# A change to a kernel

A Trainium2 kernel in raw Bass. Each change is traced through the code before it is run; then its result is given, and at the end why.

## The kernel

This version passes the check below. Parts that the changes do not touch are left out, as marked.

~~~python
from contextlib import ExitStack
import concourse.bass as bass
from concourse import mybir
F32 = mybir.dt.float32
I32 = mybir.dt.int32
BF16 = mybir.dt.bfloat16
F16 = mybir.dt.float16
F32R = mybir.dt.float32r
ALU = mybir.AluOpType
ACT = mybir.ActivationFunctionType
AX = mybir.AxisListType
ds = bass.ds
P = 128
N, D = 6250, 256
NT = -(-N // P)
NP = NT * P
# ... lines 17 to 26 left out
GW = GT * P
HW = GW // 2
U = 4
S = 4
SU = S * U
AHEAD = SU - U
V = 8
LAYERS = 5
# ... lines 35 to 40 left out
START = 1
TW = D + 4
AW = HEADS + HX
TRI = 3 * HEADS
GAW = AW + TRI // 2
def chunks_of(edges):
    most = (edges + NT * (P - 1)) // P
    return -(-most // SU) * SU
NC1 = chunks_of(E1)
NC2 = chunks_of(E2)
FIRST_A, CUTS_A, DVE_A, DVE_C = 160, (48, 176), 27, 24
# ... lines 52 to 58 stand in the diff
KEYS = NT + HK
LQ = -(-(-(-(E1 - HW_N * E1 // NT) // P) + 1) // SU) * SU
LIGHT = (LQ - 1) * P
HEAVY = E1 - LIGHT
HQ = -(-(HEAVY // P + 1) // SU) * SU
NQ = LQ + HQ
LP = -(-(LQ + NT - 1) // SU) * SU
HP = -(-(-(-HEAVY // P) + HK - 1) // SU) * SU
NPR = LP + HP
assert NQ % SU == 0 and LP == LQ + NT - 1 and HEAVY <= HW_N * E1 // NT and NPR <= 1024 and HP < 512
PAIR_ROW, PAIR_SLOT, PAIR_LAND, PAIR_FREE = 32, NPR, 2 * NPR, 2 * NPR + NPR // U
PAIR_HEAVY, PAIR_END = PAIR_FREE + NQ // U, PAIR_FREE + NQ // U + HW_N
# ... lines 71 to 82 left out
class Chain:
    def __init__(self, eng, sem, base=0):
        self.eng, self.sem, self.n = eng, sem, base
    def __call__(self, ins, wait=True):
        self.n = self.n + 1
        ins.then_inc(self.sem, 1)
        if wait:
            self.eng.wait_ge(self.sem, START + self.n)
def hold(eng):
    eng.nop(nofuse=True)
# ... lines 93 to 108 left out
class Sort:
    def __init__(self, sp, sh, T, nchunks, key, rec, row, cw, one, cuts=(), keys=NT, win=None,
                 by_dve=None):
# ... lines 112 to 125 left out
        self.after = sp.sb("after", [lanes, nchunks])
# ... lines 127 to 133 left out
        self.link, self.summed, self.turned = sp.sem("link"), sp.sem("summed"), sp.sem("turned")
# ... lines 135 to 143 left out
    def dve_keys(self, nc, dve):
        link = Chain(dve, self.link)
# ... lines 146 to 162 left out
    def act(self, nc, act):
        act.wait_ge(self.keyed, START + 1)
        spare = [r.bitcast(BF16)[:, 0:self.T] for r in self.rank]
        for n in range(self.by_act + 2):
            if n > 1:
                act.wait_ge(self.summing, START + n - 1)
            nc.scalar.activation(spare[n % 2], self.by16, ACT.Relu, bias=self.sh.below_key[:, ds(self.by_dve + n, 1)],
                                 scale=1.0, accum_out=self.above[:, ds(n, 1)]).then_inc(self.summing, 1)
    def dve_places(self, nc, dve):
        sh, parts, before, keys = self.sh, self.parts, self.begun_at, self.by_dve
        found = [m.bitcast(BF16)[:, 0:self.T] for m in self.mask]
        def counted(w, j):
            dve.wait_ge(self.link, START + before + w - 1)
            nc.vector.tensor_scalar(found[j], self.by16, sh.wincol[0:parts, ds(w, 1)], 0.0, ALU.is_equal, ALU.add,
                                    accum_out=self.count[:, ds(w, 1)]).then_inc(self.link, 1)
# ... lines 178 to 180 left out
        link, keys = Chain(dve, self.link, before + keys), self.keys
# ... lines 182 to 194 left out
        for part, (t0, t1) in enumerate(zip(self.cuts, self.cuts[1:])):
# ... lines 196 to 205 left out
    def _tables(self, nc, dve, link):
# ... lines 207 to 211 left out
        for n, b in enumerate(range(0, self.nchunks, 512)):
# ... lines 213 to 216 left out
    def _place(self, nc, dve, link, t0, t1, more):
        sh, parts, n_t, before = self.sh, self.parts, t1 - t0, link.n
        win, pos, keys = self.by16[:, t0:t1], self.pos[:, t0:t1], self.keys
        mask, rank = [m[:, t0:t1] for m in self.mask], [r[:, t0:t1] for r in self.rank]
        per = 4 if more else 3
        def placed(w, n):
            done = before + w * per
            for j in range(n):
                dve.wait_ge(self.link, START + done - n + 1 + j)
                nc.vector.tensor_scalar(mask[j], win, sh.wincol[0:parts, ds(w + j, 1)], None,
                                        ALU.is_equal).then_inc(self.link, 1)
            for j in range(n):
                dve.wait_ge(self.link, START + done + 1 + j)
                hold(dve)
                nc.vector.tensor_tensor_scan(rank[j], self.one.to_broadcast([parts, n_t]),
                                             mask[j], self.start[0:parts, ds(w + j, 1)], ALU.mult,
# ... lines 233 to 237 left out
            for j in range(n if more else 0):
                dve.wait_ge(self.link, START + done + n + j + 1)
                hold(dve)
                nc.vector.tensor_copy(self.start[0:parts, ds(w + j, 1)],
# ... lines 242 to 244 left out
        dve.wait_ge(self.link, START + before + keys * per)
        link = Chain(dve, self.link, before + keys * per)
# ... lines 247 to 273 left out
class PackedSort(Sort):
    def __init__(self, sp, sh, T, key, rec, row, one, rows, srcs, win):
# ... lines 276 to 281 left out
        self.heavy_at, self.heavy_end = tables[:, PAIR_HEAVY:PAIR_HEAVY + HW_N], tables[:, PAIR_END:PAIR_END + HK]
# ... lines 283 to 285 left out
        self.marks, self.cum, self.low = sp.sb("marks", [P, 3, keys]), sp.sb("cum", [P, keys]), sp.sb("low", [P, keys])
        self.cols, self.split = sp.sb("cols", [HK, 6]), [sp.sb(f"split{n}", [k, P]) for n, k in enumerate((NT, HK))]
# ... lines 288 to 294 left out
        self.total, self.before = sp.sb("total", [P, 1]), self.sums[:, self.spare + 8:self.spare + 9]
        self.at, self.over = sp.sb("at", [P, HW_N]), sp.sb("over", [P, HW_N])
        self.totalled, self.ranked = sp.sem("totalled"), sp.sem("ranked")
    PARTS = ((0, NT, 0, LP, 0, LQ), (NT, KEYS, LP, NPR, LQ, NQ))
# ... lines 299 to 301 left out
    def _mark(self, nc, dve, link):
# ... lines 303 to 310 left out
        link(nc.vector.tensor_tensor(self.within, self.upto[:, HW_N:HW_N + NT], self.upto[:, 0:NT], ALU.subtract))
# ... lines 312 to 316 left out
        link(nc.vector.tensor_scalar(self.at, sh.wincol[:, 0:HW_N], sh.first[:, 0:1], None, ALU.add))
# ... lines 318 to 324 left out
        link(nc.vector.tensor_scalar(cand, away, float(HW_N), None, ALU.is_lt))
# ... lines 326 to 340 left out
    def _tables(self, nc, dve, link):
        sh, keys, row = self.sh, self.keys, slice(PAIR_ROW, PAIR_ROW + 1)
        ends = self.ends[:, 1:keys + 1]
        last, cut, begin = (self.marks[:, n, :] for n in range(3))
# ... lines 345 to 364 left out
        for n, (k0, k1, p0, p1, c0, c1) in enumerate(self.PARTS):
# ... lines 366 to 407 left out
        nc.tensor.matmul(self.before, self.sh.below, self.total, start=True, stop=True).then_inc(self.ranked, 1)
# ... lines 409 to 426 left out
        for n, (k0, k1, _, _, c0, c1) in enumerate(self.PARTS):
# ... lines 428 to 430 left out
    def __init__(self, sp, T, row, rec, table, last_lanes=P):
        self.T, self.row, self.rec, self.table, self.last_lanes = T, row, rec, table, last_lanes
# ... lines 433 to 454 left out
def numbers_of(nc, engine, table, at, n, high):
    return nc.values_load_multi_w_load_instructions(
        table[0:1, ds(at, n)], engines=[engine], min_val=0, max_val=high,
        skip_runtime_bounds_check_because="PackedSort makes it from counts of windows and chunks")[1]
class Gather:
    def __init__(self, sp, nchunks, nodes, table, width, place=True):
        self.table, self.width = table, width
# ... lines 462 to 470 left out
    def _fetch(self, nc, i, s):
        for u in range(U):
            c = i * SU + s * U + u
            nc.gpsimd.indirect_dma_start(
                out=self.rows[s][:, u, :], out_offset=None, in_=self.table,
                in_offset=bass.IndirectOffsetOnAxis(ap=self.nodes(c), axis=0)).then_inc(self.here[s], 16)
class Aggregate:
    def __init__(self, sp, sh, g, edges, cw, agg, agge=None, place=True, by=None):
# ... lines 479 to 504 left out
    def _matrices(self, nc, dve, it, i, s, edge_terms):
        dve.wait_ge(self.g.used, START + it * SU + s * U)
        hold(dve)
        for u in range(U):
            c = i * SU + s * U + u
            place, weight = self.edges[:, ds(c, 1), 1], self.edges[:, ds(c, 1), 2]
            ins = nc.vector.tensor_scalar(self.hot[s][:, u, :], self.sh.iota, place, weight, ALU.is_equal, ALU.mult)
        ins.then_inc(self.hot_ready, 1)
    def _sums(self, nc, dve, it, i, s, edge_terms):
        for u, w in enumerate(windows_of(nc, mybir.EngineType.DVE, self.cw, i * SU + s * U, U)):
            dve.wait_ge(self.g.used, START + it * SU + (s * U + u + 1 + AHEAD))
            dve.wait_ge(self.added[(u - 1) % U], START + it * S + s + (u > 0))
            to = self.agg[:, :, ds(w * P, P)]
            prod = self.bank[u][:, 0:D].rearrange("p (f n) -> p f n", f=FB)
            nc.vector.tensor_tensor(to, to, prod, ALU.add).then_inc(self.added[u], 1)
            if edge_terms:
                dve.wait_ge(self.edge_added, START + it * SU + (s * U + u + U))
                te = self.agge[:, ds(w * P, P)]
# ... lines 523 to 532 left out
class FromList(Gather):
    def pool_layer(self, nc, pool, l, a, edge_terms):
        for i in range(chunks_in(l) // SU):
            if i:
                free = numbers_of(nc, mybir.EngineType.Pool, a.free, i * S - (S - 1), S, NPR)
# ... lines 538 to 544 left out
class PairAggregate(Aggregate):
# ... lines 546 to 572 left out
    def _matrices(self, nc, dve, l, i, s, edge_terms):
        dve.wait_ge(self.g.used, START + pairs_before(l) + i * SU + s * U)
        hold(dve)
        if edge_terms:
            windows = windows_of(nc, mybir.EngineType.DVE, self.cw, i * SU + s * U, U)
        for u in range(U):
            c = i * SU + s * U + u
            place, weight = self.place[:, ds(c, 1)], self.weight[:, ds(c, 1)]
            if edge_terms:
                ins = nc.vector.scalar_tensor_tensor(self.hot[s][:, u, :], self.sh.iota, place,
                                                     self.by[:, ds(windows[u] * P, P)], ALU.is_equal, ALU.mult,
# ... lines 584 to 605 left out
    def act(self, nc, act, l, edge_terms, zero, before_set, after_set):
        for i in range(0, self.turns_in(l)):
            it = pairs_before(l) // SU + i
            land = numbers_of(nc, mybir.EngineType.Activation, self.land, i * S, S, NQ // U)
            for s in range(S):
                before_set(i, s)
                near, attr = self.near[s % self.HALVES], self.attr[s % self.HALVES]
                slots = numbers_of(nc, mybir.EngineType.Activation, self.slots, i * SU + s * U, U, SU - 1)
                act.wait_ge(self.g.used, START + it * SU + (s * U + AHEAD - (self.HALVES - 1) * U))
                act.wait_ge(self.landed, (land[s] & 255) + (START + chunks_before(l) // U))
                for u, slot in enumerate(slots):
                    nc.scalar.copy(near[:, u, :], self.flat[:, ds(slot * TW, TW)]).then_inc(self.copied, 1)
                if edge_terms:
                    act.wait_ge(self.copied, START + it * SU + (s * U + U))
                    hold(act)
                    for u, slot in enumerate(slots):
                        nc.scalar.activation(attr[:, u, :], self.raw.rearrange("p t w -> p (t w)")[
                            :, ds(slot * RC + 2, 4)], ACT.Identity, bias=zero[:, 0:1],
                                             scale=near[:, u, D:D + 1]).then_inc(self.attr_made, 1)
                after_set(i, s)
    def sp(self, nc, sp, l, edge_terms):
# ... lines 627 to 634 left out
        def give(i, s, done):
            sp.wait_ge(self.attr_made, done + START)
            hold(sp)
            sp.dma_start(self.raw[:, s * U:(s + 1) * U, :],
                         self.listed[:, ds(i * SU + s * U, U), :]).then_inc(self.raw_here[s], 16)
# ... lines 640 to 648 left out
        for i in range(1, turns):
            free = numbers_of(nc, mybir.EngineType.SP, self.free, i * S - (S - 1), S, NPR)
# ... lines 651 to 655 left out
class Blocks:
    RING, LEAD = 3, 32
    APART = -(-GCODES // 512) * 512
    def __init__(self, sp, sh, rows, take, table):
        tables = rows[PAIR_ROW:PAIR_ROW + 1, :].bitcast(I32)
        self.sh, self.table = sh, table
        self.windows, self.end = tables[:, PAIR_KEY:PAIR_KEY + HP], tables[:, PAIR_END:PAIR_END + HK]
        self.source, self.cell = take(P, HP), take(P, HP)
        self.codes = take(P, GCODES // 2).bitcast(F16)
        self.src_hot = [take(P, P // 2).bitcast(BF16) for _ in range(self.RING)]
        self.cell_hot = [take(P, GCODES // 2).bitcast(BF16) for _ in range(self.RING)]
# ... lines 667 to 671 left out
        self.stored = [sp.sem(f"stored{j}", dma=True) for j in range(2)]
# ... lines 673 to 676 left out
    def half(self, j):
        return self.bank[:, j * self.APART:j * self.APART + GCODES]
    def dve(self, nc, dve):
        nc.vector.memset(self.zero, 0.0).then_inc(self.zeroed, 1)
        for j in range(2):
            nc.vector.memset(self.half(j), 0.0).then_inc(self.clear, 1)
        for n in range(HW_N // HG):
# ... lines 684 to 686 left out
        for n in range(HP):
            j = n % self.RING
            if n >= self.RING:
                dve.wait_ge(self.paired, START + n - self.RING + 1)
# ... lines 691 to 694 left out
    def pe(self, nc, pe):
        for n in range(0, HP, 4):
            for k, w in enumerate(numbers_of(nc, mybir.EngineType.PE, self.windows, n, 4, HK - 1)):
                j = (n + k) % self.RING
# ... lines 699 to 701 left out
                for b in range(0, GCODES, 512):
                    m = min(512, GCODES - b)
                    ins = nc.tensor.matmul(self.bank[:, ds((w & 1) * self.APART + b, m)], self.src_hot[j],
# ... lines 705 to 707 left out
    def act(self, nc, act):
        act.wait_ge(self.zeroed, START + 1)
        act.wait_ge(self.ready, START + 1)
        for w in range(HK):
            if w % 4 == 0 and w + 1 < HK:
                ends = numbers_of(nc, mybir.EngineType.Activation, self.end, w, min(4, HK - w), HP)
            if w > 1:
                act.wait_ge(self.stored[w % 2], w // 2 * 16)
# ... lines 716 to 720 left out
            nc.scalar.copy(self.kept[w % 2], self.half(w % 2)).then_inc(self.taken, 1)
            act.wait_ge(self.taken, START + w + 1)
            nc.scalar.activation(self.half(w % 2), self.zero.to_broadcast([P, GCODES]),
                                 ACT.Identity).then_inc(self.clear, 1)
    def sp(self, nc, sp):
        for w in range(HK):
            at = w // NT * GCODES
            sp.wait_ge(self.taken, START + w + 1)
            hold(sp)
            sp.dma_start(self.table[w % NT, :, at:at + GCODES], self.kept[w % 2]).then_inc(self.stored[w % 2], 16)
        for j in range(2):
            sp.wait_ge(self.stored[j], len(range(j, HK, 2)) * 16)
class Dense:
# ... lines 734 to 744 stand in the diff
    def __init__(self, sp, sh, rows, table, blocks, banks, at_of):
        tables = rows[PAIR_ROW:PAIR_ROW + 1, :].bitcast(I32)
        self.sh, self.table, self.blocks, self.bank = sh, table, blocks, banks
        self.at = tables[:, PAIR_HEAVY:PAIR_HEAVY + HW_N]
        flat = sh.h.rearrange("p f n -> p (f n)")
        self.halves = at_of("dense_halves", 0, self.TABLE).rearrange("p (k q d) -> p k q d", k=HW_N, q=2)
        slots = self.TABLE + self.SLOTS * self.SLOT
        assert slots <= FB * NP
        self.slot = [flat[:, self.TABLE + j * self.SLOT:self.TABLE + (j + 1) * self.SLOT].bitcast(F16).rearrange(
            "p (w c) -> p w c", w=self.SPAN) for j in range(self.SLOTS)]
        inside = (FB * NP - slots) // self.CHUNK
        self.chunk = [at_of(f"dense_chunk{j}", slots + j * self.CHUNK, self.CHUNK) for j in range(min(inside, self.RING))]
        self.chunk += [sp.sb(f"dense_chunk{j}", [P, self.CHUNK], F32R) for j in range(len(self.chunk), self.RING)]
        self.fresh_here = sp.sem("dense_fresh_here", dma=True)
        self.here = [sp.sem(f"dense_here{j}", dma=True) for j in range(self.SLOTS)]
        self.cut, self.split = sp.sem("dense_cut"), sp.sem("dense_split")
        self.widened, self.spent = sp.sem("dense_widened"), sp.sem("dense_spent")
        self.scaled, self.joined = sp.sem("dense_scaled"), sp.sem("dense_joined")
    def of_set(self, k):
        return range(k * self.CHUNKS // self.SETS, (k + 1) * self.CHUNKS // self.SETS)
    def ended(self, g):
# ... lines 766 to 776 stand in the diff
        act.dma_start(self.slot[j][:, 0:n, :],
# ... lines 778 to 792 stand in the diff
        d, k = l - 1, i * S + s - self.FIRST
        if k < 0:
            return
        for c in self.of_set(k):
            (g, w), at = divmod(c, HW_N), d * self.CHUNKS + c
            (unit, m), n = divmod(c, self.PER), self.width(g)
            load = d * self.LOADS + unit
            if m == 0:
                act.wait_ge(self.here[load % self.SLOTS], (load // self.SLOTS + 1) * 16)
            if m == 1 and unit and unit - 1 + self.SLOTS < self.LOADS:
                act.wait_ge(self.widened, START + at - 1)
                hold(act)
                self.load_blocks(nc, act, d, unit - 1 + self.SLOTS)
            if at >= self.RING:
                act.wait_ge(self.spent, START + at - self.RING + 1)
            nc.scalar.copy(self.chunk[at % self.RING][:, 0:n * P].rearrange("p (w c) -> p w c", w=n),
                           self.slot[load % self.SLOTS][:, 0:n, m * P:(m + 1) * P]).then_inc(self.widened, 1)
    def pe(self, nc, pe, l, i, s):
        d, k = l - 1, i * S + s - self.FIRST
        if k < 0:
            return
        for c in self.of_set(k):
# ... lines 815 to 821 stand in the diff
                bank = self.bank[(g * FB + f) % len(self.bank)]
                for half in range(2):
                    ins = nc.tensor.matmul(bank[:, 0:n * P], self.halves[:, w, half, f * P:(f + 1) * P],
                                           self.chunk[at % self.RING][:, 0:n * P], start=(w == 0 and half == 0),
                                           stop=(w == HW_N - 1 and half == 1))
            ins.then_inc(self.spent, 1)
# ... lines 828 to 840 stand in the diff
        if groups:
            settled()
        for g in groups:
            n, at = self.width(g) * P, g * self.SPAN * P
            dve.wait_ge(self.spent, START + d * self.CHUNKS + (g + 1) * HW_N)
            for f in range(FB):
                u = d * self.UNITS + g * FB + f
                bank = self.bank[(g * FB + f) % len(self.bank)][:, 0:n]
                nc.vector.tensor_tensor(bank, bank, self.sh.dinv_row[:, at:at + n], ALU.mult).then_inc(self.scaled, 1)
                dve.wait_ge(self.scaled, START + u + 1)
# ... lines 851 to 853 left out
def group_rows(table, g):
    return table[ds(g * GW, GW), :].rearrange("(t p) d -> p t d", p=P)
class Grow:
    HB1, HB2, PRES, SLOTS1, SLOTS2, HIDS = 4, 2, 3, 3, 4, 4
    LEAD, COST1, COST2 = 64, 5.0, 1.76
    def __init__(self, sp, sh, spare, room, x0, both, x2, first, router, mixture):
# ... lines 860 to 877 left out
        self.pre = [sp.ps(f"pre{j}", [P, 512])[:, 0:HW] for j in range(self.PRES)]
# ... lines 879 to 896 left out
        self.link = sp.sem("link")
# ... lines 898 to 943 left out
    def pe(self, nc, pe):
        sh = self.sh
        def up1(g, b):
            for m in range(2):
                k, at = (g * self.HB1 + b) * 2 + m, g * GW + m * HW
                if k >= self.PRES:
                    pe.wait_ge(self.act1, START + k - self.PRES + 1)
                for f in range(FB):
                    ins = nc.tensor.matmul(self.pre[k % self.PRES], self.v1[:, f, b * P:(b + 1) * P],
                                           self.tok[:, f, at:at + HW], start=(f == 0), stop=(f == FB - 1))
# ... lines 954 to 1011 left out
        def up2(n):
# ... lines 1013 to 1015 left out
            for b in range(self.HB2):
                for m in range(2):
                    k, at = (n * self.HB2 + b) * 2 + m, g * GW + m * HW
                    if k >= self.PRES:
                        pe.wait_ge(self.act2, START + k - self.PRES + 1)
                    for f in range(FB):
                        ins = nc.tensor.matmul(self.pre[k % self.PRES], self.w1[:, e, f, b * P:(b + 1) * P],
                                               self.tok[:, f, at:at + HW], start=(f == 0), stop=(f == FB - 1))
# ... lines 1024 to 1053 left out
    def act(self, nc, act):
        def relu(g, b):
            if g > 1 and b == 0:
                act.wait_ge(self.y1, START + (g - 1) * GT)
            for m in range(2):
                k = (g * self.HB1 + b) * 2 + m
                act.wait_ge(self.pre1, START + k + 1)
                nc.scalar.activation(self.hid1[g % 2][:, b, m * HW:(m + 1) * HW], self.pre[k % self.PRES], ACT.Relu,
# ... lines 1062 to 1074 left out
        def gelu(n):
# ... lines 1076 to 1078 left out
            for b in range(self.HB2):
                for m in range(2):
                    k = (n * self.HB2 + b) * 2 + m
                    act.wait_ge(self.pre2, START + k + 1)
                    nc.scalar.activation(self.hid2[n % self.HIDS][:, b, m * HW:(m + 1) * HW], self.pre[k % self.PRES],
# ... lines 1084 to 1207 left out
class Norm:
    def __init__(self, sp, sh, src, normed=None, both=None, tok=None, head=None, head_out=None, add=None,
# ... lines 1210 to 1219 left out
        self.link, self.stored = sp.sem("link"), sp.sem("stored")
# ... lines 1221 to 1241 left out
    def sp(self, nc, sp):
        def load(g, j):
            sp.dma_start(self.x[j % self.depth], group_rows(self.src, g)).then_inc(self.here[j % self.depth], 16)
        def load_next(g, j):
            done = g + (2 - self.depth)
            sp.wait_ge(self.stored, START + done * (16 * self.stores))
# ... lines 1248 to 1251 left out
        def store(g, j):
            if self.summed is not None:
# ... lines 1254 to 1257 left out
                sp.dma_start(group_rows(self.summed, g), self.x[j % self.depth]).then_inc(self.stored, 16)
            sp.wait_ge(self.out_done, START + g + 1)
            hold(sp)
            if self.normed is not None:
                sp.dma_start(group_rows(self.normed, g), self.xn).then_inc(self.stored, 16)
            if self.both is not None:
                sp.dma_start(group_rows(self.both, g), self.sum).then_inc(self.stored, 16)
# ... lines 1265 to 1272 left out
        sp.wait_ge(self.stored, START + NG * 16 * self.stores)
    PER = 3
    def dve(self, nc, dve):
        def group(g, j, i, last):
# ... lines 1277 to 1296 left out
            if self.normed is not None or self.both is not None:
                dve.wait_ge(self.stored, START + g * (16 * self.stores))
# ... lines 1299 to 1366 left out
class LastNorm:
    BUFS = 3
    def __init__(self, sp, sh, src, head, h16, known, summed, table, take):
        self.sh, self.src, self.head, self.h16, self.summed, self.table = sh, src, head, h16, summed, table
        self.att, self.row, self.prod, self.node, self.low = known
# ... lines 1372 to 1380 left out
        self.stored = [sp.sem(f"stored{j}", dma=True) for j in range(self.BUFS)]
        self.head_here, self.att_here = sp.sem("head_here", dma=True), sp.sem("att_here", dma=True)
        self.applied, self.add_turned, self.added = sp.sem("applied"), sp.sem("add_turned"), sp.sem("added")
        self.var_done, self.root_done, self.link = sp.sem("var_done"), sp.sem("root_done"), sp.sem("link")
        self.xn_done, self.turned, self.copied = sp.sem("xn_done"), sp.sem("turned"), sp.sem("copied")
        self.head_done, self.head_used, self.row_ready = sp.sem("head_done"), sp.sem("head_used"), sp.sem("row_ready")
    def sp(self, nc, sp, head, att, weights):
        def load(g):
            j = g % self.BUFS
            if g >= self.BUFS:
                sp.wait_ge(self.stored[j], g // self.BUFS * 16)
# ... lines 1392 to 1394 left out
        def store_rows(g):
            sp.wait_ge(self.row_ready, START + g + 1)
            hold(sp)
            sp.dma_start(group_rows(self.table, g), self.row[:, g * GT:(g + 1) * GT, :]).then_inc(self.rows_stored, 16)
# ... lines 1399 to 1401 left out
        for n, of in enumerate(att):
            sp.dma_start(self.att[:, n, :], of.partition_broadcast(P)).then_inc(self.att_here, 16)
        load(2)
        for g in range(NG):
            sp.wait_ge(self.added, START + (g + 1) * GT)
            hold(sp)
            sp.dma_start(group_rows(self.summed, g), self.x[g % self.BUFS]).then_inc(self.stored[g % self.BUFS], 16)
# ... lines 1409 to 1415 left out
        for j in range(self.BUFS):
            sp.wait_ge(self.stored[j], len(range(j, NG, self.BUFS)) * 16)
# ... lines 1418 to 1479 left out
    def dve(self, nc, dve):
        link = Chain(dve, self.link)
# ... lines 1482 to 1512 left out
        def rows(g):
            here = slice(g * GT, (g + 1) * GT)
            h16, row, prod, rest = self.h16[:, here], self.row[:, here], self.prod[:, here], self.low[:, here]
# ... lines 1516 to 1542 left out
class Degree:
    COLS = 16
    STEPS = -(-E1T // COLS)
    def __init__(self, sp, sh, win, rec, out):
# ... lines 1547 to 1551 left out
        self.low, self.dinv = sp.sb("low", [NT, P]), sp.sb("dinv", [NT, P])
# ... lines 1553 to 1558 left out
        self.stored = sp.sem("stored", dma=True)
    def columns(self, i):
        return min(self.COLS, E1T - i * self.COLS)
    def dve_end(self, nc, dve):
# ... lines 1563 to 1565 left out
        nc.vector.tensor_scalar(self.low, self.deg, 1.0, None, ALU.min).then_inc(self.floored, 1)
# ... lines 1567 to 1571 left out
        nc.vector.tensor_tensor(self.dinv, self.dinv, self.low, ALU.mult).then_inc(self.dinv_done, 1)
# ... lines 1573 to 1602 left out
    def sp(self, nc, sp):
        sp.wait_ge(self.dinv_done, START + 1)
        sp.dma_start(self.out, self.dinv).then_inc(self.stored, 16)
        sp.wait_ge(self.stored, 16)
class LayerWeights:
    def __init__(self, sp, mlp_w, mlp_b, ew1, ew2, bn_g, bn_b):
        self.d = mlp_w, mlp_b, ew1, ew2, bn_g, bn_b
        self.w = sp.sb("w", [P, 2 * FB, D])
        self.ewt, self.b = sp.sb("ewt", [P, LAYERS, FB, 4]), sp.sb("b", [P, LAYERS * FB])
        self.bn_g, self.bn_b = (sp.sb(n, [P, LAYERS * FB]) for n in ("bn_g", "bn_b"))
        self.loaded, self.ew_clear = sp.sem("loaded", dma=True), sp.sem("ew_clear")
        self.w_here = sp.sem("w_here", dma=True)
    LOADED = (3 + 1 + LAYERS) * 16
# ... lines 1616 to 1619 left out
    def sp(self, nc, sp):
# ... lines 1621 to 1629 left out
        for l in range(LAYERS):
            sp.dma_start(self.ewt[:, l, 1, 0:3], ew2[l].rearrange("k p -> p k"),
                         allow_slow_non_contiguous=True).then_inc(self.loaded, 16)
class Layers:
    TILES = NP // HW
    LAST = N - (NP // HW - 1) * HW
    RING = 2 * GT
    STORES = [(g * GT, g * GT + GT, g % 2) for g in range(NG - 1)] + [(NT - GT, NT - 3, 0), (NT - 3, NT, 2)]
    STORED = (4, 3, 1)
    def __init__(self, sp, sh, scat, edges, pairs, table, blocks, given):
        self.sh, self.scat, self.given, self.table = sh, scat, given, table
        self.w, self.ewt, self.b, self.bn_g, self.bn_b = given.w, given.ewt, given.b, given.bn_g, given.bn_b
        self.loaded, self.w_here = given.loaded, given.w_here
        self.g = FromList(sp, NQ, lambda c: edges[:, c:c + 1], table, TW, place=False)
# ... lines 1644 to 1647 left out
        self.rows = place[:, 0:self.RING * TW].rearrange("p (t w) -> p t w", t=self.RING)
# ... lines 1649 to 1651 left out
        self.stats, self.mv = sp.sb("stats", [P, FB, self.TILES, 6]), sp.sb("mv", [P, FB, 2])
# ... lines 1653 to 1656 left out
        self.edge_banks = [self.own[:, o, 0:HW] for o in range(FB)] + [bank[:, 0:HW] for bank in self.a.bank]
        self.edge_made, self.edge_joined = sp.sem("edge_made"), sp.sem("edge_joined")
        self.ewp = tabled[0:4, 0, 0:D]
        self.link, self.var_done, self.root_done = sp.sem("link"), sp.sem("var_done"), sp.sem("root_done")
        self.zeroed, self.begun = sp.sem("zeroed"), sp.sem("begun", dma=True)
        self.normed, self.cleared, self.edge_clear = sp.sem("normed"), sp.sem("cleared"), sp.sem("edge_clear")
        self.tab_done, self.row_done = sp.sem("tab_done"), sp.sem("row_done")
        self.stored = [sp.sem(f"stored{n}") for n in range(3)]
        self.ew_made, self.ew_kept = sp.sem("ew_made"), sp.sem("ew_kept")
        self.own_done, self.own_added = sp.sem("own_done"), sp.sem("own_added")
        self.dense = Dense(sp, sh, rows, table, blocks, [self.own[:, o, :] for o in range(FB)] +
                           [tabled[:, k, :] for k in range(2)], sh.inside_h)
        self.relu_done, self.bn_ready = sp.sem("relu_done"), sp.sem("bn_ready")
    def own_base(self, l):
        return l * self.TILES
# ... lines 1672 to 1679 stand in the diff
            words = D if l else TW
            for t0, t1, n in self.STORES:
                sp.wait_ge(self.row_done, START + l * NT + t1)
                hold(sp)
                at = t0 % self.RING
                sp.dma_start(self.table[t0 * P:t1 * P, 0:words].rearrange("(t p) d -> p t d", p=P),
                             self.rows[:, at:at + t1 - t0, 0:words]).then_inc(self.stored[n], 16)
            self.a.sp(nc, sp, l, l == 0)
# ... lines 1688 to 1693 stand in the diff
        act.wait_ge(self.begun, 1)
        act.wait_ge(self.loaded, LayerWeights.LOADED)
        act.wait_ge(self.zeroed, START + 1)
        def clear(l):
            for m in range(self.TILES):
                for f in range(FB):
                    ins = nc.scalar.activation(sh.agg[:, f, m * HW:(m + 1) * HW], self.zero.to_broadcast([P, HW]),
                                               ACT.Identity, bias=self.b[:, l * FB + f:l * FB + f + 1])
                ins.then_inc(self.cleared, 1)
        def normalise(l):
            act.wait_ge(self.bn_ready, START + l)
            for m in range(self.TILES):
                for f in range(FB):
                    here = sh.h[:, f, m * HW:(m + 1) * HW]
                    ins = nc.scalar.activation(here, here, ACT.Relu, bias=sh.shift[:, f:f + 1],
                                               scale=sh.scale[:, f:f + 1])
                ins.then_inc(self.normed, 1)
        for l in range(LAYERS):
            if l:
                normalise(l)
# ... lines 1714 to 1721 stand in the diff
                    self.dense.act(nc, act, l, i, s, h_free)
            def after_set(i, s, l=l):
                if l:
                    self.dense.widen(nc, act, l, i, s)
            self.a.act(nc, act, l, l == 0, self.zero, before_set, after_set)
            for b in range(U):
                act.wait_ge(self.a.added[b], START + pairs_before(l + 1) // U)
            if l:
                act.wait_ge(self.dense.joined, START + l * Dense.UNITS)
            for m in range(self.TILES):
                act.wait_ge(self.own_added, START + self.own_base(l + 1))
                if l == 0:
                    act.wait_ge(self.edge_joined, START + (m + 1) * FB)
                here = slice(m * HW, (m + 1) * HW)
# ... lines 1736 to 1738 left out
    def pool(self, nc, pool):
        nc.gpsimd.memset(self.agge, 0.0).then_inc(self.edge_clear, 1)
        at = GROW_D + SPREAD_D + BUILD_D
        self.scat.pool(nc, pool, at, at + FIRST_D)
        at = at + FIRST_D
        for l in range(LAYERS):
            for n in range(3):
                pool.wait_ge(self.stored[n], START + (l + 1) * (self.STORED[n] * 16))
            hold(pool)
            self.g.pool_layer(nc, pool, l, self.a, l == 0)
            if l + 1 < LAYERS:
                self.scat.pool(nc, pool, at, at + PER_D[l])
                at = at + PER_D[l]
    def pe(self, nc, pe):
# ... lines 1753 to 1755 left out
        def nodes(l):
            w = self.w
            pe.wait_ge(self.w_here, (l + 1) * 16)
            for t in range(NT):
                if l:
                    pe.wait_ge(self.normed, START + (l - 1) * self.TILES + ((t + 1) * P - 1) // HW + 1)
# ... lines 1762 to 1772 left out
        def own(l, m):
            pe.wait_ge(self.own_added, START + self.own_base(l) + m)
            hold(pe)
            for o in range(FB):
                for kk in range(FB):
                    ins = nc.tensor.matmul(self.own[:, o, 0:HW], self.w[:, kk, o * P:(o + 1) * P],
                                           sh.h[:, kk, ds(m * HW, HW)], start=(kk == 0),
                                           stop=(l == 0 and kk == FB - 1))
                if l:
                    ins = nc.tensor.matmul(self.own[:, o, 0:HW], self.ewm[:, o * P:(o + 1) * P],
                                           self.agge[:, ds(m * HW, HW)], start=False, stop=True)
            ins.then_inc(self.own_done, 1)
        def edge(m):
            for o in range(FB):
# ... lines 1787 to 1789 left out
                nc.tensor.matmul(self.edge_banks[n % len(self.edge_banks)], self.ewm[:, o * P:(o + 1) * P],
                                 self.agge[:, m * HW:(m + 1) * HW], start=True, stop=True).then_inc(self.edge_made, 1)
        pe.wait_ge(self.begun, 1)
        pe.wait_ge(self.loaded, LayerWeights.LOADED)
        for l in range(LAYERS):
# ... lines 1795 to 1797 left out
            for i in range(self.a.turns_in(l)):
                for s in range(S):
# ... lines 1800 to 1803 left out
                    if l:
                        self.dense.pe(nc, pe, l, i, s)
            if l == 0:
                pe.wait_ge(self.ew_kept, START + 1)
                pe.wait_ge(self.a.edge_added, START + NPR + U)
                pe.wait_ge(self.own_added, START + self.TILES)
                for b in range(U):
                    pe.wait_ge(self.a.added[b], START + NPR // U)
                for m in range(self.TILES):
                    edge(m)
    def dve(self, nc, dve):
        sh = self.sh
        link = Chain(dve, self.link)
# ... lines 1817 to 1820 left out
        def node_rows(l):
            per = [0, 0, 0]
            for t0, t1, n in self.STORES:
                if l or t0 >= self.RING:
                    dve.wait_ge(self.stored[t0 // GT % 2], START + (l * self.STORED[t0 // GT % 2] +
                                                                   max(0, t0 // GT // 2)) * 16)
                if l and t0 // GT == 0:
                    dve.wait_ge(self.stored[2], START + l * 16)
                at = t0 % self.RING
# ... lines 1830 to 1832 left out
                for t in range(t0, t1):
                    dve.wait_ge(self.tab_done, START + l * NT + t + 1)
                    nc.vector.tensor_scalar(self.rows[:, t % self.RING, 0:D], self.tab[t % self.ntab],
# ... lines 1836 to 1838 left out
        def add_own(at, m):
            dve.wait_ge(self.own_done, START + at + m + 1)
            hold(dve)
            here = sh.agg[:, :, ds(m * HW, HW)]
            nc.vector.tensor_tensor(here, here, self.own[:, :, 0:HW], ALU.add).then_inc(self.own_added, 1)
        def add_edge(m):
            for o in range(FB):
                n = m * FB + o
                here = sh.agg[:, o, m * HW:(m + 1) * HW]
# ... lines 1848 to 1850 left out
        def after_set(l, i, s):
# ... lines 1852 to 1854 left out
            if m is not None:
                settled()
                add_own(self.own_base(l), m)
                dve.wait_ge(self.own_added, START + self.own_base(l) + m + 1)
            if l:
                self.dense.dve(nc, dve, l, i, s, settled)
        def spread(l, m, n):
            dve.wait_ge(self.relu_done, START + l * self.TILES + m + 1)
            for o in range(FB):
                ins = nc.vector.bn_stats(self.stats[:, o, m, :], sh.h[:, o, m * HW:m * HW + n])
            return ins
        for l in range(LAYERS):
            node_rows(l)
            dve.wait_ge(self.cleared, START + (l + 1) * self.TILES)
            for n in range(3):
                dve.wait_ge(self.stored[n], START + (l + 1) * (self.STORED[n] * 16))
# ... lines 1871 to 1875 left out
            for m in range(self.TILES):
                if l == 0:
                    add_edge(m)
                    if m:
                        spread(l, m - 1, HW)
                elif m < self.TILES - 1:
                    spread(l, m, HW)
            link(spread(l, self.TILES - 1, self.LAST))
# ... lines 1884 to 1901 left out
class Shares:
    def __init__(self, sp, v, E, all_first, share, tiles=None):
        self.v, self.E, self.all_first, self.share = v, E, all_first, share
        if tiles is None:
            tiles = [sp.sb(n, [P, NT, E]) for n in ("rank", "cmp", "ex")] + [sp.sb(n, [P, NT]) for n in ("most", "total")]
        self.rank, self.cmp, self.ex, self.most, self.total = tiles
        self.low_done, self.ex_done = sp.sem("gate_low"), sp.sem("gate_ex")
    def dve(self, nc, dve, link):
        E = self.E
# ... lines 1911 to 1927 left out
EARLY, BESIDE = 3, 4
# ... lines 1929 to 1932 left out
class Tail:
    EARLY, ALL = EARLY, XD
    STORED = EARLY * NG
    AT = {unit: n for n, unit in enumerate(ORDER)}
# ... lines 1937 to 1949 left out
    def __init__(self, sp, sh, h16, table, edges, cw, share, known, weights, spent, ys, room, base, out, hots):
        self.base, self.out, self.hots = base, out, hots
        self.sh, self.h16, self.table, self.edges, self.cw = sh, h16, table, edges, cw
# ... lines 1953 to 1968 left out
        self.att, self.row, self.prod, self.node, self.low = known
# ... lines 1970 to 2002 left out
        halves = lambda bank: [bank[:, 0:D], bank[:, D:2 * D]]
# ... lines 2004 to 2024 left out
    def sp(self, nc, sp):
# ... lines 2026 to 2067 left out
        sp.wait_ge(self.y_stored, START + self.STORED * 16)
        self.sp_sum(nc, sp)
    def sp_sum(self, nc, sp):
# ... lines 2071 to 2084 left out
        sp.wait_ge(self.split, START + (self.ALL_STEPS - 1) * 4 + 1)
# ... lines 2086 to 2100 left out
        at, last = (NG - 1) * GW, (NG - 1) % bufs
# ... lines 2102 to 2135 left out
    def act(self, nc, act):
# ... lines 2137 to 2145 left out
        def lift(g, j):
# ... lines 2147 to 2150 left out
            nc.scalar.copy(self.all[:, ds(k * U, U), :], self.rows[s][:, :, 0:AW]).then_inc(self.kept, 1)
# ... lines 2152 to 2195 left out
        nc.scalar.activation(self.low, self.low, ACT.Exp).then_inc(self.self_ex, 1)
# ... lines 2197 to 2228 left out
    def pe(self, nc, pe):
# ... lines 2230 to 2308 left out
        def windows(k):
# ... lines 2310 to 2370 left out
    def dve(self, nc, dve):
        sh = self.sh
        link = Chain(dve, self.link)
# ... lines 2374 to 2408 left out
        def largest(g, j, last):
# ... lines 2410 to 2413 left out
            windows = windows_of(nc, mybir.EngineType.DVE, self.cw, k * U, U)
# ... lines 2415 to 2447 left out
        def cut(k, h, part):
            pay, rest, pay3 = self.pay[h], self.pay_rest, self.pay3[h]
            dve.wait_ge(self.split, START + k * 4 + (part + 1))
            if part == 0:
                nc.vector.tensor_copy(pay3[:, 0], pay).then_inc(self.split, 1)
            elif part == 1:
                nc.vector.tensor_tensor(rest, pay, pay3[:, 0], ALU.subtract).then_inc(self.split, 1)
            elif part == 2:
                nc.vector.tensor_copy(pay3[:, 1], rest).then_inc(self.split, 1)
# ... lines 2457 to 2477 left out
        def pays(k):
# ... lines 2479 to 2486 left out
            nc.vector.tensor_tensor(pay, rows[:, :, HEADS:AW].rearrange("p u (a x) -> p u a x", a=HEADS), ex,
                                    ALU.mult).then_inc(self.split, 1)
# ... lines 2489 to 2539 left out
class AddTurned:
    def __init__(self, sp, sh, table):
        self.sh, self.table = sh, table
# ... lines 2543 to 2546 left out
    def sp(self, nc, sp):
        def load(t, j, n):
            sp.wait_ge(self.turned, START + t - 1) if n is None else sp.wait_ge(self.turned, START)
            hold(sp)
            sp.dma_start(self.x[j], self.table[ds(t * P, P), :]).then_inc(self.here[j], 16)
# ... lines 2552 to 2588 left out
        self.made, self.taken, self.link, self.coded = sp.sem("made"), sp.sem("taken"), sp.sem("link"), sp.sem("coded")
# ... lines 2590 to 2631 left out
        link = Chain(dve, self.link)
# ... lines 2633 to 2660 left out
def program(nc, x, src, dst, edge_attr_4, edge_weight, L0_gnn_W1, L0_gnn_b1, L0_gnn_W2, L0_gnn_b2, L0_ffn_router_w,
# ... lines 2662 to 2664 left out
    table = lambda name, shape: nc.dram_tensor(name, shape, F32, kind="Internal").ap()
# ... lines 2666 to 2674 left out
    with ExitStack() as whole:
# ... lines 2676 to 2689 left out
        def cut(whole_tile, begin=0):
# ... lines 2691 to 2726 left out
        def setup(space):
# ... lines 2728 to 2734 left out
            stored, listA_here = sp_.sem("stored", dma=True), sp_.sem("listA_here", dma=True)
# ... lines 2736 to 2745 left out
            with nc.Block() as block:
                @block.sync
                def _(sp):
# ... lines 2749 to 2760 left out
                    sp.dma_start(x0[0:N, :], x).then_inc(stored, 16)
                    sp.wait_ge(padded, START + 4)
                    hold(sp)
                    sp.dma_start(x0[N:NP, :], zero).then_inc(stored, 16)
                    for pad, lst in zip(pads[1:], (listC, listD)):
                        sp.dma_start(lanes(lst), pad.rearrange("p c w -> p (c w)")).then_inc(stored, 16)
                    sp.wait_ge(stored, 4 * 16)
# ... lines 2768 to 2947 left out
        def messages(space):
# ... lines 2949 to 2988 left out
            with ExitStack() as part:
                build = Blocks(Space(nc, part, sp_.sems, "msg_blocks"), sh, rows, cut(sh.agg, NQ * RC), blocks)
# ... lines 2991 to 3122 left out
~~~

## The check

Each version is built for the chip and then run in the instruction-level simulator with its race detector on. The run must end, and the outputs must be finite and agree with the reference within bounds. A version can fail by a data race, a semaphore race, a deadlock, NaN or inf, wrong values, a read of memory that it has not written, or a refusal by the build. The simulator fills memory that was never written with NaN and refuses most reads of bytes that still belong to an earlier tile.

## Change 1, to the kernel above

~~~diff
--- before.py
+++ after.py
@@ -52,7 +52,7 @@
 GROW_D, SPREAD_D, BUILD_D, FIRST_D, PER_D = 4, 14, 220, 36, (70, 52, 52, 52)
 EVERY, RINGS = 8, 3
 RA, RC, RD = 3, 6, 2
-HW_N, HG = 20, 2
+HW_N, HG = 22, 2
 HCODES = HW_N * P
 GCODES = HCODES // HG
 HK = HG * NT
@@ -734,11 +734,14 @@
     SPAN = 2
     GROUPS = -(-NT // SPAN)
     UNITS = GROUPS * FB
-    QUARTERS, SLOTS, RING = 4, 3, 4
+    QUARTERS, SLOTS, RING = 11, 5, 3
     PER = HW_N // QUARTERS
     LOADS = GROUPS * QUARTERS
-    OWN_LAST = (NP // HW - 1) * 5 // 4
-    LOAD, SPLIT, BLOCKS, FIRST, LAG = OWN_LAST + 3, OWN_LAST + 8, OWN_LAST + 14, OWN_LAST + 16, 2
+    OWN_SETS, OWN_TILES = 7, 5
+    OWN_LAST = (NP // HW - 1) * OWN_SETS // OWN_TILES
+    PARTS = 5
+    CUT = [n * HW_N // 5 for n in range(6)]
+    BLOCKS, SPLIT, FIRST, LAG = OWN_LAST + 4, OWN_LAST + 4, OWN_LAST + 10, 2
     SETS = LP // U - FIRST
     CHUNKS = GROUPS * HW_N
     TABLE, SLOT, CHUNK = HW_N * 2 * D, SPAN * PER * P // 2, SPAN * P
@@ -766,11 +769,12 @@
         return ((g + 1) * HW_N * self.SETS - 1) // self.CHUNKS
     def width(self, g):
         return min(self.SPAN, NT - g * self.SPAN)
-    def load_table(self, nc, act, l, k0, n):
-        windows = numbers_of(nc, mybir.EngineType.Activation, self.at, k0, n, NT - 1)
-        for k, w in enumerate(windows):
-            act.dma_start(self.halves[:, k0 + k, 1, :].bitcast(F32),
-                          self.table[ds(w * P, P), 0:D]).then_inc(self.fresh_here, 16)
+    def load_table(self, nc, sp):
+        for k0 in range(0, HW_N, 4):
+            windows = numbers_of(nc, mybir.EngineType.SP, self.at, k0, min(4, HW_N - k0), NT - 1)
+            for k, w in enumerate(windows):
+                sp.dma_start(self.halves[:, k0 + k, 1, :].bitcast(F32),
+                             self.table[ds(w * P, P), 0:D]).then_inc(self.fresh_here, 16)
     def load_blocks(self, nc, act, d, unit):
         g, q = divmod(unit, self.QUARTERS)
         n, j = self.width(g), (d * self.LOADS + unit) % self.SLOTS
@@ -778,15 +782,8 @@
                       self.blocks[g * self.SPAN:g * self.SPAN + n, :, q * self.PER * P:(q + 1) * self.PER * P].rearrange(
                           "w p c -> p w c")).then_inc(self.here[j], 16)
     def act(self, nc, act, l, i, s, ready):
-        n, per = i * S + s - self.LOAD, HW_N // S
-        if n == 0:
+        if i * S + s == self.BLOCKS:
             ready()
-        if 0 <= n < S:
-            for k0 in range(n * per, (n + 1) * per, 4):
-                self.load_table(nc, act, l, k0, min(4, (n + 1) * per - k0))
-        if i * S + s == self.BLOCKS:
-            act.wait_ge(self.split, START + l * S)
-            hold(act)
             for unit in range(self.SLOTS):
                 self.load_blocks(nc, act, l - 1, unit)
     def widen(self, nc, act, l, i, s):
@@ -815,7 +812,7 @@
             (g, w), at = divmod(c, HW_N), d * self.CHUNKS + c
             n = self.width(g)
             if w == 0:
-                pe.wait_ge(self.split, START + l * S)
+                pe.wait_ge(self.split, START + l * self.PARTS)
                 pe.wait_ge(self.joined, START + d * self.UNITS + max(0, g * FB + FB - len(self.bank)))
             pe.wait_ge(self.widened, START + at + 1)
             for f in range(FB):
@@ -828,13 +825,12 @@
     def dve(self, nc, dve, l, i, s, settled):
         d, k = l - 1, i * S + s - self.FIRST
         n = i * S + s - self.SPLIT
-        if 0 <= n < S:
+        if 0 <= n < self.PARTS:
             if n == 0:
                 dve.wait_ge(self.fresh_here, l * HW_N * 16)
-            per = HW_N // S
-            high, low = (self.halves[:, n * per:(n + 1) * per, half, :] for half in range(2))
+            high, low = (self.halves[:, self.CUT[n]:self.CUT[n + 1], half, :] for half in range(2))
             fresh = low.bitcast(F32)
-            link = Chain(dve, self.cut, d * S + n)
+            link = Chain(dve, self.cut, d * self.PARTS + n)
             link(nc.vector.tensor_copy(high, fresh))
             nc.vector.tensor_tensor(low, fresh, high.bitcast(F32), ALU.subtract).then_inc(self.split, 1)
         groups = [g for g in range(self.GROUPS) if k == min(self.ended(g) + self.LAG, self.SETS - 1)]
@@ -1672,8 +1668,9 @@
     def own_at(self, l, i, s):
         if l == 0:
             return i if s == S - 1 and i < self.TILES else None
-        n = -(-(i * S + s) * 4 // 5)
-        return n if n < self.TILES and n * 5 // 4 == i * S + s else None
+        sets, tiles = Dense.OWN_SETS, Dense.OWN_TILES
+        n = -(-(i * S + s) * tiles // sets)
+        return n if n < self.TILES and n * sets // tiles == i * S + s else None
     def sp(self, nc, sp):
         nc.sync.sem_inc(self.begun, 1)
         for l in range(LAYERS):
@@ -1688,6 +1685,13 @@
             if l + 1 < LAYERS:
                 sp.wait_ge(self.own_done, START + self.own_base(l) + self.TILES)
                 hold(sp)
+            if l:
+                sp.wait_ge(self.own_done, START + self.own_base(l) + self.TILES)
+                for n in range(3):
+                    sp.wait_ge(self.stored[n], START + (l + 1) * (self.STORED[n] * 16))
+                hold(sp)
+                self.dense.load_table(nc, sp)
+            if l + 1 < LAYERS:
                 self.given.mix(sp, l + 1)
     def act(self, nc, act):
         sh = self.sh
@@ -1714,8 +1718,6 @@
             clear(l)
             def h_free(l=l):
                 act.wait_ge(self.own_done, START + self.own_base(l + 1))
-                for n in range(3):
-                    act.wait_ge(self.stored[n], START + (l + 1) * (self.STORED[n] * 16))
                 hold(act)
             def before_set(i, s, l=l):
                 if l:
~~~

### Trace

1. The hunks, in order.
- `HW_N` goes 20 -> 22. It moves HCODES, GCODES, LQ, HQ, LP, HP, PAIR_END, `at`/`over`, `Blocks`, and the Dense table.
- Dense constants: `QUARTERS, SLOTS, RING` = 11, 5, 3; own tiles at 7 sets per 5; `PARTS`, `CUT`; BLOCKS, SPLIT, FIRST.
- `load_table` moves from the ACT queue to SP (`halves`, `fresh_here`).
- `Dense.act` loses the table loads and the `split` wait.
- `Dense.pe` and `Dense.dve` use five parts (`split`, `cut`).
- `own_at` takes the new ratio.
- `Layers.sp` gains waits and the load; `h_free` loses the `stored` waits.

2. Sizes. NT = 49 and NP = 6272. The stores and the stats give TILES = 14 with HW = 448. HCODES = 2816 and GCODES = 1408. APART = ceil(1408/512)*512 = 1536, as for 1280. Matmul columns are 512, 512, 384. `half(0)` and `half(1)` start at 0 and 1536, whole banks apart, and each fp32 matmul piece stays within one 2 KiB bank, as the Trainium skill's PSUM page requires. Codes up to 1407 are exact in F16.

3. Does an assert on the pair counts fail? LQ is a multiple of 16, so LQ + 48 is too, and `LP == LQ + NT - 1` holds. LIGHT >= E1 - 22*E1//49 by construction, so the HEAVY test holds. E1 is not printed. With 100000 as a trial value: LQ = 432, HEAVY = 44832, HQ = 352, NQ = 784, LP = 480, HP = 448, NPR = 928. All limits hold. HP rises from 416 to 448, still below 512. Under the trial value NQ and NPR do not change.

4. Space of `Blocks` in `sh.agg`, in words of 12544: start 4704, source and cell 896, codes 704, src_hot 192, cell_hot 2112, together 8608. A `kept` pair of fp32 size adds 2816, giving 11424. It fits. The width behind the PAIR tables is left out; they grow by two words before PAIR_END.

5. Dense space. TABLE = 22*512 = 11264, SLOT = 2*2*128//2 = 256, and slots = 11264 + 1280 = 12544 = FB*NP exactly, so `assert slots <= FB * NP` holds by equality. `inside` = 0, so three chunks of 256 words come from `sp.sb`. Before, one of four was inside and three outside. SBUF growth here is zero. A slot viewed as F16 is 512 elements = 2 windows * 256 columns, matching PER*P. Two more DMA semaphores appear; the total in use is not printed.

6. Class body: `CUT = [n * HW_N // 5 for n in range(6)]` uses only a global and a literal, so it evaluates: 0, 4, 8, 13, 17, 22. All 22 windows are covered.

7. `own_at`. Tiles 0..13 fall at n*7//5 = 0,1,2,4,5,7,8,9,11,12,14,15,16,18. Inverse test: k=4 gives ceil(20/7)=3 with 21//5=4; k=11 gives 8 with 56//5=11; k=18 gives 13 with 91//5=18. Gaps k=3,6,10,13,17 give None. Does any tile get lost? k=9 gives ceil(45/7)=7 and 49//5=9. None is lost. OWN_LAST = 18, BLOCKS = SPLIT = 22, FIRST = 28.

8. Block slots. LOADS = 275 and PER = 2. `load_blocks` reads columns q*256 up to 2816. Loads 0..4 start at set 22. At chunk 2u+1 with u >= 1 the code waits `widened` for 2u chunks, so unit u-1 is fully read, then loads u+4 into slot (u+4)%5 = (u-1)%5. The last is u=270 loading 274. Each slot has its own semaphore, and the earlier load was waited for at `m == 0`, so two loads never share a count in flight, the hazard the Trainium skill's DMA page names. 275 divides by 5, so the layers join evenly.

9. Chunk ring of three. ACT waits `spent` for at-2 chunks before writing chunk `at`: chunk at-3 is spent. SETS = 120 - 28 = 92 with 550 chunks, at most 6 per set. Can widening set k block on PE set k? Yes, it waits for PE to spend within the same set, but PE needs from ACT only the copies issued before `after_set`, and each chunk's `widened`. PE advances, so no cycle.

10. PSUM bank reuse. Group g needs group g-2 joined. The first chunk of g is in set ((22g+1)*92-1)//550, and g-2 ends in set (22(g-1)*92-1)//550. The numerators differ by 2116, so the gap is 3 or 4. The DVE join comes at end+2, at latest one set before PE waits. Could this be circular? DVE's work of set k-1 needs PE's sums no later than set k, which precede `self.dense.pe` of set k if the omitted lines 1800-1803 hold them. At the tail: group 22 ends at 84 and joins at 86; group 24 starts at 88; group 23 joins at 90 and group 24 at 91. It closes, though tighter than before (2016/500 gave at least 4).

11. Split. DVE handles parts at sets 22..26. `Chain(dve, self.cut, d*5+n)` waits START+d*5+n+1, matching one increment per part. `split` gains 5 per layer and PE waits START+l*5 at set 28, two sets after the last part. The own banks are read by DVE before `split`, with an `own_added` wait, so reuse by the dense matmuls is ordered.

12. Was the ACT wait on `split` protecting the slots? Slots start at word 11264 and `halves` ends there: disjoint. All of h is last read by the own matmuls, and `h_free` still waits for every `own_done` of layer l. Own tile 13 is at set 18, ACT waits at set 22: no cycle. Earlier h accesses by bn_stats and `normalise` precede through `bn_ready`, `normed` and PE.

13. SP table load. Who wrote the table? SP's stores; the three `stored` waits now stand on SP before `load_table`, together with `own_done`. The destination in h is therefore free. Groups of windows are 4,4,4,4,4,2, so `fresh_here` gets 22*16 = 352 per layer, and DVE waits l*352. The next layer's stores into the table follow `row_done`, which DVE issues after that wait, so the read comes before the rewrite. An F32-to-F32 plain DMA from SP is legal HWDGE. `self.at` was already read per layer by ACT.

14. Does SP reach the load in time? It stands after `self.a.sp(nc, sp, l, l == 0)`. If that call walked all turns for l >= 1, DVE at set 22 would wait for `fresh_here` forever. Its printed `give` waits on `attr_made`, incremented only under `if edge_terms`, so for l >= 1 these waits could never be met beyond layer 0's count; the loop must be for layer 0 only. The guard itself is in lines 640-648, left out. The load needs only own tile 13 at set 18, before 22. For l=4 the load runs without `mix`. For l=0 there is no load, and dense starts at l=1.

15. Weighing. No fault is found in the printed lines. The riskiest new access is the SP write of `halves` over h, closed by `sp.wait_ge(self.own_done, START + self.own_base(l) + self.TILES)` and read after `dve.wait_ge(self.fresh_here, l * HW_N * 16)`. What remains is unseen: the guard in `a.sp`, table widths and the semaphore total. The forecast is a pass.

Verdict before the run: it passes the check (chance of passing: 80 in 100).

### Result

The version deadlocked.

~~~text
DeadlockException: Deadlock detected!
simulate(): machine quiescent with 7 timeline(s) still parked — deadlock:
  Core 0: DVE waits for SP, SP waits for PL, PL waits for ACT, ACT waits for PE, PE waits for DVE.
  Core 0: DVE is stuck at I-175718 (TensorCopy, kernel.py:834): p5_layers_dense_fresh_here (Sem143) is 0 and must be >= 352. SP I-57662 (DMACopy, kernel.py:776) would add 16, but comes 86 instructions after I-57398, where SP is stuck; 87 more instructions would add to it.
  Core 0: SP is stuck at I-57398 (EventSemaphore): p5_layers_here3 (Sem255) is 3520 and must be >= 3584. PL I-114595 (DMACopy, kernel.py:474) would add 16, but comes 2 instructions after I-114592, where PL is stuck; 407 more instructions would add to it.
  Core 0: PL is stuck at I-114592 (EventSemaphore, just before kernel.py:474): p5_layers_copied (Sem122) is 1033 and must be >= 1036. ACT I-80184 (TensorCopy, kernel.py:617) would add 1, but comes 3 instructions after I-80180, where ACT is stuck; 1815 more instructions would add to it.
  Core 0: ACT is stuck at I-80180 (RegisterAlu, just before kernel.py:617): p5_layers_used (Sem110) is 1037 and must be >= 1041. PE I-130956 (Matmult, kernel.py:600) would add 1, but comes 2 instructions after I-130954, where PE is stuck; 1823 more instructions would add to it.
  Core 0: PE is stuck at I-130954 (EventSemaphore, just before kernel.py:600): p5_layers_hot_ready (Sem111) is 257 and must be >= 258. DVE I-175726 (TensorScalarPtr, kernel.py:586) would add 1, but comes 6 instructions after I-175718, where DVE is stuck; 455 more instructions would add to it
~~~

## Trying a fix

DVE at `dve.wait_ge(self.fresh_here, l * HW_N * 16)` needs 352 = 22 * 16 and has 0. SP issues those loads only after `self.a.sp` and is still inside it: `here3` needs 3584 = 56 * 64, has 3520. Thus it waits on gathers in layer 1 too, where step 14 inferred otherwise from `give`. Pool waits for `copied`, ACT for `used`, PE for `hot_ready`, DVE for the table. The change that put `self.dense.load_table(nc, sp)` behind the walk set it off. The load must follow own tile 13, yet precede DVE's part at set 22. SP before the walk would likely withhold landings that tile needs; its inner loop is largely left out. ACT's hook at `BLOCKS` is printed, so the load and its `stored` waits go there.

~~~diff
--- before.py
+++ after.py
@@ -770,10 +770,10 @@
     def width(self, g):
         return min(self.SPAN, NT - g * self.SPAN)
-    def load_table(self, nc, sp):
+    def load_table(self, nc, act):
         for k0 in range(0, HW_N, 4):
-            windows = numbers_of(nc, mybir.EngineType.SP, self.at, k0, min(4, HW_N - k0), NT - 1)
+            windows = numbers_of(nc, mybir.EngineType.Activation, self.at, k0, min(4, HW_N - k0), NT - 1)
             for k, w in enumerate(windows):
-                sp.dma_start(self.halves[:, k0 + k, 1, :].bitcast(F32),
-                             self.table[ds(w * P, P), 0:D]).then_inc(self.fresh_here, 16)
+                act.dma_start(self.halves[:, k0 + k, 1, :].bitcast(F32),
+                              self.table[ds(w * P, P), 0:D]).then_inc(self.fresh_here, 16)
     def load_blocks(self, nc, act, d, unit):
         g, q = divmod(unit, self.QUARTERS)
@@ -785,4 +785,5 @@
         if i * S + s == self.BLOCKS:
             ready()
+            self.load_table(nc, act)
             for unit in range(self.SLOTS):
                 self.load_blocks(nc, act, l - 1, unit)
@@ -1686,11 +1687,4 @@
                 sp.wait_ge(self.own_done, START + self.own_base(l) + self.TILES)
                 hold(sp)
-            if l:
-                sp.wait_ge(self.own_done, START + self.own_base(l) + self.TILES)
-                for n in range(3):
-                    sp.wait_ge(self.stored[n], START + (l + 1) * (self.STORED[n] * 16))
-                hold(sp)
-                self.dense.load_table(nc, sp)
-            if l + 1 < LAYERS:
                 self.given.mix(sp, l + 1)
     def act(self, nc, act):
@@ -1719,4 +1713,6 @@
             def h_free(l=l):
                 act.wait_ge(self.own_done, START + self.own_base(l + 1))
+                for n in range(3):
+                    act.wait_ge(self.stored[n], START + (l + 1) * (self.STORED[n] * 16))
                 hold(act)
             def before_set(i, s, l=l):
~~~

ACT reaches `BLOCKS` = 22 before its copies of that set and waits only for own tile 13, due at set 18, and finished stores; DVE then gets 22 * 16 per layer. The order against reads of `sh.h` stays with `own_done`, and no space or semaphore is added. New are six calls of `numbers_of` in one hook, which may press on ACT's registers. The dense part has not yet run, so the three-chunk ring or the closer bank joins may still hide a fault. Chance of passing: 80 in 100.

The patched version passed the check.

The run confirms that the loads on ACT's queue end the deadlock; a chip was not tried. The patch cures the fault without switching off a wait. It gives up the move of `load_table` to SP, and with `BLOCKS` and `SPLIT` both at set 22 it keeps no set between load and split, where `LOAD` stood five before `SPLIT`. The remark on a load before the walk rests on left-out lines and stays untested.

## Why change 1 failed

The rule comes from the code and the message: an in-order queue cannot serve a load behind waits that need work which the load's consumer does only after its wait for the load. Before the change, ACT issued the loads from `before_set`, in step with the sets and ahead of `SPLIT`. A chip would hang too, since the Trainium skill's page on debugging hangs names unsatisfiable semaphore waits as a cause; not run.

The trace in hindsight. Step 14 asked the right question and closed it wrongly: "the loop must be for layer 0 only". It argued from `give`, whose `attr_made` wait is on a semaphore incremented only with edge terms. At most that bears on `give`, not on the whole method.

The printed code pointed the other way. ACT waits in every layer for `self.landed` at `(land[s] & 255) + (START + chunks_before(l) // U)`, whose base grows across layers, and no printed line adds to it. The increment therefore stands in lines left out, and those of `a.sp` are a candidate. The message settles that SP waits on gathers there in layer 1. The step's "The load needs only own tile 13 at set 18" is therefore false, because the load also stood behind the rest of `a.sp`.

Step 13 listed the waits directly around the load and not the call in front of it. The order that step 15 names for the access holds, but its forecast of a pass is false: the access is never reached, because of the walk in `a.sp`, whose guard the step named as unseen. The later risks that steps 9 and 10 weighed, the ring of three chunks and the closer bank joins, did not show as faults: the patched version keeps both and passes.

To carry over. When a DMA is moved to another engine's queue, list everything already in front of it there, whole-layer loops included, and check that none of those waits needs, directly or through other engines, work that an engine does only after it has waited for this DMA. A helper with one branch for layer 0 is not thereby idle in the other layers.
